# Decoder stack with cross-attention, retention, feed-forward stages and layer normalisation

A Trainium2 kernel in raw Bass, and a series of changes to it. Each change is traced through the code, then its result is given.

Sync loads weights and per-batch context by DMA. GpSimd splits fp32 operands into f32r `hi` and `lo` parts, and the tensor engine forms the printed matrix products with the three matmuls of `three`. The scalar engine applies activations and moves PSUM results into `hi` parts. The vector engine computes the maxima, the remaining `lo` parts, the gating and the normalisation statistics. Each engine runs its own instruction stream and only semaphore counts order one against another: the compute engines' attention loops over the `NB` batches are traced with Python integers at their ends and with a `Fori` register in between, and `wait_apart` follows each register-valued wait of its own with an increment of `apart`.

## The inputs

The reference program's inputs, by name, type and shape:

~~~text
x: float32 [8, 100, 512]
ctx_1024: float32 [8, 722, 512]
mask_BxS2_ik0: int32 [8, 722]
L0_attn_lmlg: float32 [512]
L0_attn_theta: float32 [512]
L0_attn_last_conv_init: float32 [512]
L0_xattn_Wq: float32 [512, 512]
L0_xattn_bq: float32 [512]
L0_xattn_Wk: float32 [512, 512]
L0_xattn_bk: float32 [512]
L0_xattn_Wv: float32 [512, 512]
L0_xattn_bv: float32 [512]
L0_xattn_Wo: float32 [512, 512]
L0_xattn_bo: float32 [512]
L0_ffn_U1: float32 [512, 128]
L0_ffn_V1: float32 [128, 2048]
L0_ffn_b1: float32 [2048]
L0_ffn_U2: float32 [2048, 128]
L0_ffn_V2: float32 [128, 512]
L0_ffn_b2: float32 [512]
L1_attn_Wq: float32 [512, 512]
L1_attn_Wk: float32 [512, 512]
L1_attn_Wv: float32 [512, 512]
L1_attn_Wo: float32 [512, 512]
L1_attn_gn_weight: float32 [512]
L1_attn_gn_bias: float32 [512]
L1_xattn_Wq: float32 [512, 512]
L1_xattn_Wkv: float32 [512, 1024]
L1_xattn_Wproj: float32 [512, 512]
L1_xattn_bproj: float32 [512]
L1_ffn_w1_w: float32 [2048, 512]
L1_ffn_w1_s: float32 [2048]
L1_ffn_w2_w: float32 [2048, 512]
L1_ffn_w2_s: float32 [2048]
L1_ffn_h1_w: float32 [2048, 2048]
L1_ffn_h1_s: float32 [2048]
L1_ffn_h2_w: float32 [2048, 2048]
L1_ffn_h2_s: float32 [2048]
L1_ffn_w3_w: float32 [512, 2048]
L1_ffn_w3_s: float32 [512]
~~~

## The kernel

This version passes the check below. Parts that the changes do not touch are left out, as marked.

~~~python
import concourse.bass as bass
from concourse import mybir
from contextlib import ExitStack
from types import SimpleNamespace
NB, T, D = 8, 100, 512
KEYS = 722
H, HD = 16, 32
P = 128
C = D // P
TOK = NB * T
HALF = TOK // 2
G = H // C
FF = 2048
M = FF // P
EPS = 1e-5
SCALE = HD ** -0.5
BLK = 1024
KA = 512
PIECES = ((0, KA), (KA, KEYS - KA))
KC = 128
NKC = -(-KEYS // KC)
PK = NKC * KC
HK = NKC // 2
RANK = 128
TAPS = NB + 1
COLUMNS = [("lmlg", C), ("theta", C), ("init", C), ("bq", C), ("bk", C), ("bv", C), ("gnw", C), ("gnb", C),
           ("b1", M), ("w1s", M), ("w2s", M), ("h1s", M), ("h2s", M), ("w3s", C)]
COL_AT = {}
for _n, _k in COLUMNS:
    COL_AT[_n] = sum(k for _, k in COLUMNS[:len(COL_AT)])
NCOL = sum(k for _, k in COLUMNS)
LN_CONV, LN_ATT0, LN_FFN0, LN_RET, LN_ATT1, LN_FFN1 = (NB * i for i in range(6))
BLOCKS = {}
# ... lines 34 to 39 left out
LN_LAST = LN_FFN1
CH_DEC, CH_ANG = 7, 16
MASKED = -1e38
LOWEST = -3e38
R_UNITS = 4 * C
def key_rows(j):
    return min(KC, KEYS - j * KC)
def decoder_kernel(nc, d):
    fp32, f32r, i32 = mybir.dt.float32, mybir.dt.float32r, mybir.dt.int32
    ACT, ALU, AX = mybir.ActivationFunctionType, mybir.AluOpType, mybir.AxisListType
    top = [-(-nc.sbuf_base // 64) * 64]
    LIMIT = nc.sbuf_usable_end
    def at(name, shape, dt):
        n = 4
        for x in shape[1:]:
            n *= x
        t = nc.alloc_sbuf_tensor_at(name, shape, dt, offset=top[0])
        top[0] += -(-n // 32) * 32
        assert top[0] <= LIMIT, (name, top[0], LIMIT)
        return t
    def pair(name, shape):
        return SimpleNamespace(hi=at(name + "_hi", shape, f32r), lo=at(name + "_lo", shape, f32r))
    ctx = ExitStack()
    with ctx:
        def sem(name):
            return ctx.enter_context(nc.semaphore(name))
# ... lines 66 to 158 left out
        def ps(name, n):
            return ctx.enter_context(nc.psum_tensor(name, [P, n], fp32))
# ... lines 161 to 175 left out
        conv_done = sem("conv_done")
        out_done = sem("out_done")
        ffn0_resid = sem("ffn0_resid")
        A = [SimpleNamespace(**{n: sem(f"{n}_{L}") for n in (
            "ctx_in0 ctx_in1 ctx_hi ctx_split k_mm k_hi k_lo v_mm v_hi v_lo q_mm q_done qs_hi qs_done "
            "s_mm maxed exped t_mm pt_hi pt_lo pv_mm o_copied rinv_done rt_mm rt_copied rb_mm o_scaled o_biased "
            "o_hi o_lo resid_done mask_in mask_done pad_done").split()}) for L in range(2)]
        F = SimpleNamespace(**{n: sem("f_" + n) for n in (
            "p_mm p_hi p_lo h_mm h_act h_hi h_lo acc_mm q_hi q_lo").split()})
        R = SimpleNamespace(**{n: sem("r_" + n) for n in (
            "tables_in q_mm q_raw rot_mm cos sin rope zero kb_hi k_ready xb_hi x_ready q_blocks v_mm v_hi v_lo s_mm "
            "decayed p_hi p_lo pv_mm g_sum g_mean g_dev g_sq g_sum2 g_eps g_root g_norm to_mm o_affine o_hi o_lo")
            .split()})
        E = SimpleNamespace(**{n: sem("e_" + n) for n in (
            "blk_used w_mm silu gated g_hi g_lo m_mm act conv_hi conv_lo").split()})
        mx_raw, apart = sem("mx_raw"), sem("apart")
        def wait(eng, s, v):
            if isinstance(v, int) and v <= 0:
                return
            eng.wait_ge(s, v)
        def wait_apart(eng, s, v):
            wait(eng, s, v)
            if not isinstance(v, int):
                eng.sem_inc(apart, 1)
        def three(out, st, mv_, first, last, n=None):
            nc.tensor.matmul(out, st[0], mv_[0], start=first, stop=False)
            nc.tensor.matmul(out, st[0], mv_[1], start=False, stop=False)
            return nc.tensor.matmul(out, st[1], mv_[0], start=False, stop=last)
        def col(name, c):
            return cols[:, COL_AT[name] + c:COL_AT[name] + c + 1]
        def cols4(name, n):
            return cols[:, COL_AT[name]:COL_AT[name] + n]
        block = ctx.enter_context(nc.Block())
        @block.sync
        def _(sp):
            def blocks(name, k0, k):
                for i in range(k0, k0 + k):
                    n = BLOCKS[name] + i
                    wait(sp, w_split, n - 1)
                    sp.dma_start(raw[:, n % 2, :], d[name][i]).then_inc(raw_in[n % 2], 16)
            def context(a, b, cs):
                for c in cs:
                    wait(sp, a.ctx_split, 4 * b + c - 1)
                    sp.dma_start(ctx_raw[:, c % 2, :], d["ctxT"][c, :, bass.ds(b * KEYS, KEYS)])\
                      .then_inc((a.ctx_in0, a.ctx_in1)[c % 2], 16)
            def attention_loads(L):
                a = A[L]
                if L == 1:
                    with nc.sync.Fori(1, NB) as b:
                        context(a, b, range(C))
                        sp.wait_ge(a.mask_done, b)
                        sp.dma_start(mask_raw[:, :], d["mask"][bass.ds(b, 1), :].broadcast_to([T, KEYS]))\
                          .then_inc(a.mask_in, 16)
                else:
                    with nc.sync.Fori(1, NB) as b:
                        context(a, b, range(C))
# ... lines 232 to 249 left out
            sp.wait_ge(F.h_mm, 2 * M)
            sp.wait_ge(F.acc_mm, 2 * M)
            for t, n in ((ctab, "cos"), (stab, "sin"), (rotm, "rotm"), (decay, "decay")):
                sp.dma_start(t[:], d[n]).then_inc(R.tables_in, 16)
            for n in ("ro", "wk1", "wv1"):
                blocks(n, 0, 2)
            sp.wait_ge(ln_in, LN_RET + NB)
            context(A[1], 0, (0, 1))
            sp.dma_start(mask_raw[:, :], d["mask"][0:1, :].broadcast_to([T, KEYS])).then_inc(A[1].mask_in, 16)
# ... lines 259 to 262 left out
            with nc.sync.Fori(0, M // 2 + 2 * M + C) as i:
                for e in range(2):
                    sp.wait_ge(w_split, 2 * i + (BLOCKS["w12"] + e - 1))
                    sp.dma_start(raw[:, e, :], d["ffn"][bass.ds(2 * i + e, 1)].rearrange("a p n -> (a p) n"))\
                      .then_inc(raw_in[e], 16)
            for b in range(NB):
                sp.wait_ge(ln_x, LN_LAST + b + 1)
                sp.dma_start(d["out"][b], x_res[:, b, :]).then_inc(out_done, 16)
            sp.wait_ge(out_done, 16 * NB)
        @block.gpsimd
        def _(pool):
            def split(name, i, hi, lo):
                n = BLOCKS[name] + i
                w = hi.shape[-1] if len(hi.shape) == 2 else hi.shape[-1] * hi.shape[-2]
                src = raw[:, n % 2, 0:w]
                if len(hi.shape) == 3:
                    src = src.rearrange("p (a b) -> p a b", a=hi.shape[1])
                wait_apart(pool, raw_in[n % 2], 16 * (n // 2 + 1))
                nc.gpsimd.tensor_copy(hi, src).then_inc(w_hi, 1)
                wait_apart(pool, w_hi, n + 1)
                nc.gpsimd.tensor_tensor(lo, src, hi, ALU.subtract).then_inc(w_split, 1)
            def split512(name, i, w):
                split(name, i, w.hi[:, 2 * i:2 * i + 2, :], w.lo[:, 2 * i:2 * i + 2, :])
            def split_context(a, b, c):
                wait_apart(pool, (a.ctx_in0, a.ctx_in1)[c % 2], 16 * (2 * b + c // 2 + 1))
                if c == 0:
                    wait_apart(pool, a.k_mm, 2 * C * b)
                nc.gpsimd.tensor_copy(cT.hi[:, c, :], ctx_raw[:, c % 2, :]).then_inc(a.ctx_hi, 1)
                wait_apart(pool, a.ctx_hi, 4 * b + c + 1)
                nc.gpsimd.tensor_tensor(cT.lo[:, c, :], ctx_raw[:, c % 2, :], cT.hi[:, c, :], ALU.subtract)\
                  .then_inc(a.ctx_split, 1)
            def split_queries(a, b):
                src = q_all[:, :, bass.ds(b * T, T)]
                wait_apart(pool, a.s_mm, H * b)
                nc.gpsimd.tensor_copy(qs.hi[:, :, :], src).then_inc(a.qs_hi, 1)
                wait_apart(pool, a.qs_hi, b + 1)
                nc.gpsimd.tensor_tensor(qs.lo[:, :, :], src, qs.hi[:, :, :], ALU.subtract).then_inc(a.qs_done, 1)
            def mask_bias(a, b):
                wait_apart(pool, a.mask_in, 16 * (b + 1))
                wait_apart(pool, a.maxed, H * b)
                nc.gpsimd.tensor_scalar(maskb[:, :], mask_raw[:, :], 0.0, MASKED, ALU.is_equal, ALU.mult)\
                  .then_inc(a.mask_done, 1)
            def root(n, s):
                wait_apart(pool, ln_mv, n + 1)
                nc.gpsimd.tensor_scalar(veps[:, s, :], mv[:, s, 1:2], EPS, None, ALU.add).then_inc(ln_eps, 1)
                wait_apart(pool, ln_eps, n + 1)
                nc.gpsimd.tensor_tensor(rstd[:, s, :], veps[:, s, :], mhalf[0:T, 0:1], ALU.pow).then_inc(ln_rstd, 1)
            def add_bias(row, b, s, n, done):
                wait_apart(pool, ln_y, n - (0 if s is None else 1))
                s = s or 0
                nc.gpsimd.tensor_tensor(resid[:, s, :], x_res[:, b, :],
                                        rows[:, row, :], ALU.add).then_inc(done, 1)
            def attention(L, row, base):
                a = A[L]
                def batch(b, last):
                    if not last:
                        for c in range(C):
                            split_context(a, b + 1, c)
                        split_queries(a, b + 1)
                        if L == 1:
                            mask_bias(a, b + 1)
                    add_bias(row, b, None, base + b, a.resid_done)
                    root(base + b, 0)
                batch(0, False)
                with nc.gpsimd.Fori(1, NB - 1) as b:
                    batch(b, False)
                batch(NB - 1, True)
# ... lines 330 to 336 left out
            split512("wv0", 1, wv)
            split_context(A[0], 0, 3)
            for i in range(2):
                split512("wq0", i, wqo)
            wait_apart(pool, small_ready, 1)
            for b in range(NB):
                root(LN_CONV + b, b % 2)
            wait_apart(pool, A[0].q_mm, 2 * C)
            for i in range(2):
                split512("wo0", i, wqo)
            wait_apart(pool, A[0].q_done, 2 * C)
            nc.gpsimd.memset(p[:, :, KEYS:PK], 0.0).then_inc(A[0].pad_done, 1)
            nc.gpsimd.memset(rinv[:, H:P], 0.0).then_inc(A[0].pad_done, 1)
            split_queries(A[0], 0)
            attention(0, 0, LN_ATT0)
            wait_apart(pool, A[0].v_mm, NKC * NB)
            wait_apart(pool, A[0].k_mm, 2 * C * NB)
            split("u1", 0, u1.hi[:, :, :], u1.lo[:, :, :])
            for i in range(2):
                sl = slice(BLK * i, BLK * (i + 1))
                split("v1", i, v1.hi[:, sl], v1.lo[:, sl])
            for i in range(2):
                sl = slice(M // 2 * i, M // 2 * (i + 1))
                split("u2", i, u2.hi[:, sl, :], u2.lo[:, sl, :])
            split("v2", 0, v2.hi[:, :], v2.lo[:, :])
            wait_apart(pool, ln_in, LN_ATT0 + NB)
            for i in range(2):
                split512("rq", i, rqo)
            wait_apart(pool, ln_x, LN_ATT0 + NB)
            for n, w in (("rk", rk), ("rv", rv)):
                for i in range(2):
                    split512(n, i, w)
            for u in range(2 * M):
                wait_apart(pool, F.h_act, u + 1)
                wait_apart(pool, F.acc_mm, u - 3)
                nc.gpsimd.tensor_copy(f_g.hi[:, u % 4, :], f_act[:, u % 4, :]).then_inc(F.h_hi, 1)
            for b in range(NB):
                add_bias(1, b, b % 2, LN_FFN0 + b, ffn0_resid)
                root(LN_FFN0 + b, b % 2)
            wait_apart(pool, F.q_lo, 2)
            nc.gpsimd.memset(qbd.hi[:].bitcast(fp32), 0.0).then_inc(R.zero, 1)
            nc.gpsimd.memset(qbd.lo[:].bitcast(fp32), 0.0).then_inc(R.zero, 1)
            wait_apart(pool, R.tables_in, 64)
            def rope_sum(u):
                m, h = u // 2 % C, u % 2
                wait_apart(pool, R.sin, u + 1)
                wait_apart(pool, R.cos, u + 1)
                nc.gpsimd.tensor_tensor(qk[u // (2 * C)][:, m, h * HALF:(h + 1) * HALF], cosx[:, u % 2, :],
                                        sinx[:, u % 2, :], ALU.add).then_inc(R.rope, 1)
            for u in range(R_UNITS):
# ... lines 387 to 400 left out
            def batch_operands(b):
                ts = bass.ds(b * T, T)
                wait_apart(pool, R.rope, R_UNITS)
                wait_apart(pool, R.s_mm, C * b)
                nc.gpsimd.tensor_copy(kb.hi[:, :, :], qk[1][:, :, ts]).then_inc(R.kb_hi, 1)
                wait_apart(pool, R.v_mm, b)
                nc.gpsimd.tensor_copy(xb.hi[:, :, :], xT.hi[:, :, ts]).then_inc(R.xb_hi, 1)
                nc.gpsimd.tensor_copy(xb.lo[:, :, :], xT.lo[:, :, ts]).then_inc(R.x_ready, 1)
                wait_apart(pool, R.kb_hi, b + 1)
                nc.gpsimd.tensor_tensor(kb.lo[:, :, :], qk[1][:, :, ts], kb.hi[:, :, :], ALU.subtract)\
                  .then_inc(R.k_ready, 1)
# ... lines 412 to 415 left out
                def p_hi(g):
                    wait_apart(pool, R.decayed, C * b + g + 1)
                    wait_apart(pool, R.pv_mm, C * b + g - 1)
                    nc.gpsimd.tensor_copy(pb.hi[:, g % 2, :], p_raw[:, g % 2, :]).then_inc(R.p_hi, 1)
# ... lines 420 to 440 left out
            retention_pool(NB, False, True)
            wait_apart(pool, ln_in, LN_RET + NB)
            for i in range(2):
                split512("wk1", i, wk)
            for i in range(2):
                split512("wv1", i, wv)
            for c in range(C):
                split_context(A[1], 0, c)
            for i in range(2):
                split512("wq1", i, wqo)
            mask_bias(A[1], 0)
            wait_apart(pool, A[1].q_mm, 2 * C)
            for i in range(2):
                split512("wo1", i, wqo)
            nc.gpsimd.memset(p[:, :, KEYS:PK], 0.0).then_inc(A[1].pad_done, 1)
            nc.gpsimd.memset(rinv[:, H:P], 0.0).then_inc(A[1].pad_done, 1)
            wait_apart(pool, A[1].q_done, 2 * C)
            split_queries(A[1], 0)
            attention(1, 2, LN_ATT1)
            def ffn_split(i, e):
                wait_apart(pool, raw_in[e], 16 * i + 16 * (BLOCKS["w12"] // 2 + 1))
                nc.gpsimd.tensor_copy(fw.hi[:, e, :], raw[:, e, :]).then_inc(w_hi, 1)
                wait_apart(pool, w_hi, 2 * i + (BLOCKS["w12"] + e + 1))
                nc.gpsimd.tensor_tensor(fw.lo[:, e, :], raw[:, e, :], fw.hi[:, e, :], ALU.subtract)\
                  .then_inc(w_split, 1)
            def split_gate(i, e):
                wait_apart(pool, E.w_mm, 4 * i + (2 * e - 2))
                ffn_split(i, e)
            def split_wide(m):
                if isinstance(m, int) and m == 0:
                    wait_apart(pool, E.w_mm, 2 * M)
                    ffn_split(M // 2, 0)
                    ffn_split(M // 2, 1)
                else:
                    wait_apart(pool, E.blk_used, m)
                    ffn_split(m + M // 2, 0)
                    wait_apart(pool, E.m_mm, 2 * m)
                    ffn_split(m + M // 2, 1)
            def gate_hi(i, q):
                wait_apart(pool, E.gated, 4 * i + q + 1)
                nc.gpsimd.tensor_copy(hid.hi[:, 2 * i + q // 2, (q % 2) * HALF:(q % 2 + 1) * HALF],
                                      gated[:, q % 2, :]).then_inc(E.g_hi, 1)
            wait_apart(pool, tx_lo, LN_ATT1 + NB)
            split_gate(0, 0)
            split_gate(0, 1)
            with nc.gpsimd.Fori(1, M // 2) as i:
                for e in range(2):
                    gate_hi(i - 1, 2 * e)
                    gate_hi(i - 1, 2 * e + 1)
                    split_gate(i, e)
            for q in range(4):
                gate_hi(M // 2 - 1, q)
            for stage, steps in enumerate((M, M, C)):
                split_wide(stage * M)
                if stage:
                    for k in range(M):
                        wait_apart(pool, E.conv_hi, (stage - 1) * M + k + 1)
                        nc.gpsimd.tensor_tensor(hid.lo[:, k, :], h_act[:, k, :], hid.hi[:, k, :], ALU.subtract)\
                          .then_inc(E.conv_lo, 1)
                with nc.gpsimd.Fori(stage * M + 1, stage * M + steps) as m:
                    split_wide(m)
            for b in range(NB):
                root(LN_FFN1 + b, b % 2)
        @block.scalar
        def _(act):
            def transposed_hi(n, b):
                act.wait_ge(tx_mm, n + 1)
                nc.scalar.activation(xT.hi[:, :, b * T:(b + 1) * T],
                                     tx_bank[n % 2][:, 0:C * T].rearrange("p (c t) -> p c t", c=C), ACT.Copy)\
                  .then_inc(tx_hi, 1)
            def queries(a, bias):
                for i in range(2 * C):
                    m, h = i // 2, i % 2
                    act.wait_ge(a.q_mm, i + 1)
                    src = psS[i % 2][:, (i // 2 % 2) * KA:(i // 2 % 2) * KA + HALF]
                    dst = q_all[:, m, h * HALF:(h + 1) * HALF]
                    if bias:
                        nc.scalar.activation(dst, src, ACT.Identity, bias=att_bq[:, m:m + 1], scale=SCALE)\
                          .then_inc(a.q_done, 1)
                    else:
                        nc.scalar.activation(dst, src, ACT.Copy, scale=SCALE).then_inc(a.q_done, 1)
            def keys_hi(L, b, g, i):
                a = A[L]
                k0, kn = PIECES[i]
                act.wait_ge(a.k_mm, 8 * b + 2 * g + i + 1)
                dst = kT.hi[:, g % 2, k0:k0 + kn]
                if L == 0:
                    nc.scalar.activation(dst, psJ[:, 0:kn], ACT.Identity, bias=col("bk", g)).then_inc(a.k_hi, 1)
                else:
                    nc.scalar.activation(dst, psJ[:, 0:kn], ACT.Copy).then_inc(a.k_hi, 1)
            def values_hi(a, b, j):
                act.wait_ge(a.v_mm, NKC * b + j + 1)
                if j == 0:
                    wait(act, a.pv_mm, H // 2 * b)
                n = key_rows(j)
                nc.scalar.activation(vv.hi[0:n, j, :], psS[j % 2][0:n, 0:D], ACT.Copy).then_inc(a.v_hi, 1)
            def attention(L):
                a = A[L]
                def exps(b, h):
                    act.wait_ge(a.maxed, H * b + h + 1)
                    src = psS[h % 2][0:T, 0:KEYS] if L == 0 else p[:, h % 2, 0:KEYS]
                    nc.scalar.activation(p[:, h % 2, 0:KEYS], src, ACT.Exp, bias=nmax[:, h % 2:h % 2 + 1],
                                         accum_out=rsum[:, h:h + 1]).then_inc(a.exped, 1)
                def probs_hi(b, h):
                    act.wait_ge(a.t_mm, H * b + h + 1)
                    pr = h // 2
                    if h % 2 == 0:
                        wait(act, a.pv_mm, H // 2 * b + pr - 1)
                    for i in range(2):
                        nc.scalar.activation(
                            pT.hi[:, pr % 2, HK * i:HK * i + HK, (h % 2) * T:(h % 2 + 1) * T],
                            psT[:, KA * i:KA * i + HK * T].rearrange("p (k t) -> p k t", k=HK), ACT.Copy)\
                          .then_inc(a.pt_hi, 1)
                def batch(b, last):
                    for t in range(H + 1):
                        if t >= 1:
                            probs_hi(b, t - 1)
                        if t < H:
                            exps(b, t)
                        g, i = t // 4 + 1, t % 4
                        if i < 2 and g < C and t < 12:
                            keys_hi(L, b, g, i)
                        if t in (14, 15) and not last:
                            keys_hi(L, b + 1, 0, t - 14)
                    if not last:
                        values_hi(a, b + 1, 0)
                        values_hi(a, b + 1, 1)
                    act.wait_ge(a.rt_mm, b + 1)
                    nc.scalar.activation(rT[:, :], psT[0:H, 0:T], ACT.Copy).then_inc(a.rt_copied, 1)
                    if not last:
                        values_hi(a, b + 1, 2)
                        values_hi(a, b + 1, 3)
                    act.wait_ge(a.o_biased if L == 0 else a.o_scaled, b + 1)
                    nc.scalar.activation(oT.hi[:, :, :], oraw[:, :, :], ACT.Copy).then_inc(a.o_hi, 1)
                    if not last:
                        values_hi(a, b + 1, 4)
                        values_hi(a, b + 1, 5)
                if L == 0:
                    act.wait_ge(A[0].pad_done, 2)
                batch(0, False)
                with nc.scalar.Fori(1, NB - 1) as b:
                    batch(b, False)
                batch(NB - 1, True)
            act.wait_ge(conv_in, 48)
            nc.scalar.activation(e1[:, :], cols4("lmlg", C), ACT.Exp).then_inc(act_chain, 1)
            act.wait_ge(dve_chain, CH_DEC)
            nc.scalar.activation(dec[:, :, :], dec[:, :, :], ACT.Exp, scale=-1.0).then_inc(act_chain, 1)
            act.wait_ge(dve_chain, CH_ANG)
# ... lines 589 to 593 left out
            for b in range(NB):
                transposed_hi(LN_CONV + b, b)
            act.wait_ge(tx_lo, NB)
            nc.scalar.activation(att_bq[:, :], cols4("bq", C), ACT.Copy, scale=SCALE).then_inc(act_chain, 1)
            act.wait_ge(act_chain, 4)
# ... lines 599 to 606 left out
            for u in range(2 * M):
                act.wait_ge(F.h_mm, u + 1)
                wait(act, F.h_lo, u - 3)
                nc.scalar.activation(f_act[:, u % 4, :], bank4b[u % 4][:, 0:HALF], ACT.Gelu_apprx_tanh,
                                     bias=col("b1", u // 2)).then_inc(F.h_act, 1)
            for h in range(2):
                act.wait_ge(F.acc_mm, 2 * M - 1 + h)
                nc.scalar.activation(f_q.hi[:, h * HALF:(h + 1) * HALF], bank4[2 * h][:, 0:HALF], ACT.Copy)\
                  .then_inc(F.q_hi, 1)
# ... lines 616 to 622 left out
            def retention_act(b, front, back):
                if front:
                    act.wait_ge(R.v_mm, b + 1)
                    wait(act, R.pv_mm, C * b)
                    nc.scalar.activation(vb.hi[:, :], psT[0:T, 0:D], ACT.Copy).then_inc(R.v_hi, 1)
# ... lines 628 to 638 left out
                retention_act(b, True, True)
            retention_act(NB, False, True)
            for b in range(NB):
                transposed_hi(LN_RET + b, b)
            for i in range(2):
                keys_hi(1, 0, 0, i)
            for j in range(NKC):
                values_hi(A[1], 0, j)
            queries(A[1], False)
            attention(1)
            for b in range(NB):
                transposed_hi(LN_ATT1 + b, b)
            def silus(i):
                for q in range(4):
                    act.wait_ge(E.w_mm, 4 * i + q + 1)
                    wait_apart(act, E.gated, 4 * i + (q - 1))
                    nc.scalar.activation(silu[:, q % 2, :], bank4[q][:, 0:HALF], ACT.Silu,
                                         scale=cols[:, bass.ds(2 * i + (COL_AT["w1s"] + q // 2), 1)])\
                      .then_inc(E.silu, 1)
            silus(0)
            with nc.scalar.Fori(1, M // 2) as i:
                silus(i)
            for stage, (name, steps, func) in enumerate((("h1s", M // 2, ACT.Gelu), ("h2s", M // 2, ACT.Gelu),
                                                         ("w3s", C // 2, ACT.Copy))):
                with nc.scalar.Fori(0, steps) as i:
                    for q in range(4):
                        wait_apart(act, E.m_mm, 4 * i + (2 * M * stage + q + 1))
                        if stage:
                            act.wait_ge(E.conv_lo, M * stage)
                        nc.scalar.activation(h_act[:, 2 * i + q // 2, (q % 2) * HALF:(q % 2 + 1) * HALF],
                                             bank4[q][:, 0:HALF], func,
                                             scale=cols[:, bass.ds(2 * i + (COL_AT[name] + q // 2), 1)])\
                          .then_inc(E.act, 1)
        @block.vector
        def _(dve):
            link = [0]
            def chain(ins):
                link[0] += 1
                ins.then_inc(dve_chain, 1)
                dve.wait_ge(dve_chain, link[0])
            def norm_stats(n, s, src):
                nc.vector.bn_stats(stats[:, s, :], src).then_inc(ln_stat, 1)
                wait_apart(dve, ln_stat, n + 1)
                nc.vector.bn_aggr(mv[:, s, :], stats[:, s, :]).then_inc(ln_mv, 1)
            def norm_apply(n, s, src, b):
                dve.wait_ge(ln_rstd, n + 1)
                nc.vector.tensor_scalar(x_res[:, b, :], src,
                                        mv[:, s, 0:1], rstd[:, s, :], ALU.subtract, ALU.mult).then_inc(ln_x, 1)
            def transposed_lo(n, b):
                dve.wait_ge(tx_hi, n + 1)
                sl = slice(b * T, (b + 1) * T)
                nc.vector.tensor_tensor(xT.lo[:, :, sl],
                                        tx_bank[n % 2][:, 0:C * T].rearrange("p (c t) -> p c t", c=C),
                                        xT.hi[:, :, sl], ALU.subtract).then_inc(tx_lo, 1)
            def keys_lo(L, b, g, i):
                a = A[L]
                k0, kn = PIECES[i]
                dve.wait_ge(a.k_hi, 8 * b + 2 * g + i + 1)
                hi, lo = kT.hi[:, g % 2, k0:k0 + kn], kT.lo[:, g % 2, k0:k0 + kn]
                if L == 0:
                    nc.vector.scalar_tensor_tensor(lo, psJ[:, 0:kn], col("bk", g), hi, ALU.add, ALU.subtract)\
                      .then_inc(a.k_lo, 1)
                else:
                    nc.vector.tensor_tensor(lo, psJ[:, 0:kn], hi, ALU.subtract).then_inc(a.k_lo, 1)
            def values_lo(a, b, j):
                dve.wait_ge(a.v_hi, NKC * b + j + 1)
                n = key_rows(j)
                nc.vector.tensor_tensor(vv.lo[0:n, j, :], psS[j % 2][0:n, 0:D], vv.hi[0:n, j, :], ALU.subtract)\
                  .then_inc(a.v_lo, 1)
            def attention(L, base):
                a = A[L]
                def head_max(b, h):
                    wait_apart(dve, a.s_mm, H * b + h + 1)
                    m = nmax[:, h % 2:h % 2 + 1]
                    if L == 0:
                        nc.vector.tensor_reduce(m, psS[h % 2][0:T, 0:KEYS], AX.X, ALU.max, negate=True)\
                          .then_inc(a.maxed, 1)
                    else:
                        if h == 0:
                            wait_apart(dve, a.mask_done, b + 1)
                        nc.vector.tensor_tensor_reduce(out=p[:, h % 2, 0:KEYS], in0=psS[h % 2][0:T, 0:KEYS],
                                                       in1=maskb[:, :], scale=1.0, scalar=LOWEST, op0=ALU.add,
                                                       op1=ALU.max, accum_out=pmax[:, h % 2:h % 2 + 1])\
                          .then_inc(mx_raw, 1)
                        dve.wait_ge(mx_raw, H * b + h + 1)
                        nc.vector.tensor_scalar(m, pmax[:, h % 2:h % 2 + 1], -1.0, None, ALU.mult)\
                          .then_inc(a.maxed, 1)
                def probs_lo(b, h):
                    pr = h // 2
                    for i in range(2):
                        dve.wait_ge(a.pt_hi, 2 * (H * b + h) + i + 1)
                        sl = (slice(None), pr % 2, slice(HK * i, HK * i + HK), slice((h % 2) * T, (h % 2 + 1) * T))
                        nc.vector.tensor_tensor(pT.lo[sl],
                                                psT[:, KA * i:KA * i + HK * T].rearrange("p (k t) -> p k t", k=HK),
                                                pT.hi[sl], ALU.subtract).then_inc(a.pt_lo, 1)
                def heads_out(b, pr):
                    dve.wait_ge(a.pv_mm, H // 2 * b + pr + 1)
                    if pr == 0:
                        wait(dve, a.o_lo, b)
                    for e in range(2):
                        g, j = divmod(2 * pr + e, G)
                        cp = nc.vector.tensor_copy(oraw[HD * j:HD * (j + 1), g, :],
                                                   psO[HD * e:HD * (e + 1), T * e:T * (e + 1)])
                    cp.then_inc(a.o_copied, 1)
                def batch(b, last):
# ... lines 744 to 765 left out
                    nc.vector.tensor_tensor(oraw[:, :, :], psT[:, 0:C * T].rearrange("p (c t) -> p c t", c=C),
                                            oraw[:, :, :], ALU.mult).then_inc(a.o_scaled, 1)
                    if L == 0:
                        dve.wait_ge(a.o_scaled, b + 1)
                        nc.vector.tensor_tensor(oraw[:, :, :], oraw[:, :, :],
                                                cols4("bv", C).unsqueeze(2).to_broadcast([P, C, T]), ALU.add)\
                          .then_inc(a.o_biased, 1)
                    if not last:
                        values_lo(a, b + 1, 3)
# ... lines 775 to 779 left out
                    dve.wait_ge(a.resid_done, b + 1)
                    dve.wait_ge(ln_in, base + b + 1)
                    dve.wait_ge(ln_x, base + b)
                    nc.vector.tensor_tensor(y[:, 0, :], psT[0:T, KA:KA + D], resid[:, 0, :], ALU.add)\
                      .then_inc(ln_y, 1)
# ... lines 785 to 793 left out
            TWO_PI = (6.28125, 1.9350051879882812e-03, 3.0199159819567e-07)
            MAGIC = 1.5 * 2.0 ** 23
            def reduce_angle(x, n):
                chain(nc.vector.tensor_scalar(n, x, 1.0 / 6.283185307179586, MAGIC, ALU.mult, ALU.add))
                chain(nc.vector.tensor_scalar(n, n, -MAGIC, None, ALU.add))
                for part in TWO_PI:
                    chain(nc.vector.scalar_tensor_tensor(x, n, -part, x, ALU.mult, ALU.add))
# ... lines 801 to 836 left out
            for b in range(NB):
                dve.wait_ge(ln_in, LN_CONV + b + 1)
                wait(dve, ln_x, LN_CONV + b - 1)
                nc.vector.tensor_copy(y[:, b % 2, :], ln_bank[b % 2][0:T, :]).then_inc(ln_y, 1)
                dve.wait_ge(ln_y, LN_CONV + b + 1)
# ... lines 842 to 850 left out
            def norm(n, b, s, src, other):
                dve.wait_ge(ln_in, n + 1)
                dve.wait_ge(ln_x, n - 1 if s is not None else n)
                s = s or 0
                nc.vector.tensor_tensor(y[:, s, :], src, other, ALU.add).then_inc(ln_y, 1)
                dve.wait_ge(ln_y, n + 1)
                norm_stats(n, s, y[:, s, :])
# ... lines 858 to 893 left out
            def query_blocks(b):
                wait(dve, R.s_mm, C * b)
                ts = bass.ds(b * T, T)
                for j in range(G):
# ... lines 898 to 908 left out
            def retention_dve(b, front, back):
                def decayed(g):
                    dve.wait_ge(R.s_mm, C * b + g + 1)
                    wait(dve, R.p_lo, C * b + g - 1)
                    nc.vector.tensor_tensor(p_raw[:, g % 2, :], bank4[g][0:T, 0:G * T],
                                            decay[:, G * g:G * (g + 1), :].rearrange("t h s -> t (h s)"), ALU.mult)\
                      .then_inc(R.decayed, 1)
                def p_lo(g):
                    dve.wait_ge(R.p_hi, C * b + g + 1)
                    nc.vector.tensor_tensor(pb.lo[:, g % 2, :], p_raw[:, g % 2, :], pb.hi[:, g % 2, :], ALU.subtract)\
                      .then_inc(R.p_lo, 1)
# ... lines 920 to 975 left out
            def gate(i, q, first=False):
                dve.wait_ge(E.silu, 4 * i + q + 1)
                if not (first and q < 2):
                    dve.wait_ge(E.g_lo, 4 * i + q - 1)
                nc.vector.scalar_tensor_tensor(gated[:, q % 2, :], bank4b[q][:, 0:HALF],
                                               cols[:, bass.ds(2 * i + (COL_AT["w2s"] + q // 2), 1)],
                                               silu[:, q % 2, :], ALU.mult, ALU.mult).then_inc(E.gated, 1)
            def gate_lo(i, q):
                dve.wait_ge(E.g_hi, 4 * i + q + 1)
                sl = (slice(None), 2 * i + q // 2, slice((q % 2) * HALF, (q % 2 + 1) * HALF))
                nc.vector.tensor_tensor(hid.lo[sl], gated[:, q % 2, :], hid.hi[sl], ALU.subtract).then_inc(E.g_lo, 1)
            def gates(i, first=False):
                for q in range(4):
                    gate(i, q, first)
                    gate_lo(i, q)
# ... lines 991 to 993 left out
            for stage in range(2):
                for k in range(M):
                    if k == 0:
                        dve.wait_ge(E.m_mm, 2 * M * (stage + 1))
                    if k == M - 1:
                        dve.wait_ge(E.act, 2 * M * (stage + 1))
                    dve.wait_ge(E.act, 2 * M * stage + 2 * k + 2)
                    nc.vector.tensor_copy(hid.hi[:, k, :], h_act[:, k, :]).then_inc(E.conv_hi, 1)
            norms(LN_FFN1, lambda b: ln_bank[b % 2][0:T, :], lambda b: x_res[:, b, :], lambda b: None)
        @block.tensor
        def _(pe):
            def keys(a, b, g, i):
                k0, kn = PIECES[i]
                wait(pe, a.k_lo, 8 * b + 2 * g + i)
                for c in range(C):
                    sl = slice(P * g, P * (g + 1))
                    mm = three(psJ[:, 0:kn], (wk.hi[:, c, sl], wk.lo[:, c, sl]),
                               (cT.hi[:, c, k0:k0 + kn], cT.lo[:, c, k0:k0 + kn]), c == 0, c == C - 1)
                mm.then_inc(a.k_mm, 1)
            def values(a, b, j):
                if j < 2:
                    wait(pe, a.exped, H * b)
                else:
                    pe.wait_ge(a.v_lo, NKC * b + j - 1)
                n, k0 = key_rows(j), KC * j
                for c in range(C):
                    mm = three(psS[j % 2][0:n, 0:D], (cT.hi[:, c, k0:k0 + n], cT.lo[:, c, k0:k0 + n]),
                               (wv.hi[:, c, :], wv.lo[:, c, :]), c == 0, c == C - 1)
                mm.then_inc(a.v_mm, 1)
            def transpose_x(n, b):
                pe.wait_ge(ln_x, n + 1)
                wait(pe, tx_lo, n - 1)
                for c in range(C):
                    mm = nc.tensor.transpose(tx_bank[n % 2][:, c * T:(c + 1) * T], x_res[:, b, c * P:(c + 1) * P],
                                             ident[0:T, 0:T])
                mm.then_inc(tx_mm, 1)
            def queries(a, w):
                for i in range(2 * C):
                    m, h = i // 2, i % 2
                    wait(pe, a.q_done, i - 3)
                    out = psS[i % 2][:, (i // 2 % 2) * KA:(i // 2 % 2) * KA + HALF]
                    for c in range(C):
                        sl, tk = slice(P * m, P * (m + 1)), slice(h * HALF, (h + 1) * HALF)
                        mm = three(out, (w.hi[:, c, sl], w.lo[:, c, sl]), (xT.hi[:, c, tk], xT.lo[:, c, tk]),
                                   c == 0, c == C - 1)
                    mm.then_inc(a.q_mm, 1)
            def attention(L, base):
                a = A[L]
                def scores(b, h):
# ... lines 1043 to 1047 left out
                    if h < 2:
                        pe.wait_ge(a.v_lo, NKC * (b + 1))
                    else:
                        pe.wait_ge(a.exped, H * b + h - 1)
                    rows_ = slice(HD * j, HD * (j + 1))
                    for k0, kn in PIECES:
                        mm = three(psS[h % 2][0:T, k0:k0 + kn], (qs.hi[rows_, g, :], qs.lo[rows_, g, :]),
                                   (kT.hi[rows_, g % 2, k0:k0 + kn], kT.lo[rows_, g % 2, k0:k0 + kn]), True, True)
                    mm.then_inc(a.s_mm, 1)
                def transposes(b, h):
                    pe.wait_ge(a.exped, H * b + h + 1)
                    wait(pe, a.pt_lo, 2 * (H * b + h))
                    if h == 0:
                        wait(pe, ln_y, base + b)
                    for k in range(NKC):
                        mm = nc.tensor.transpose(psT[:, KA * (k // HK) + T * (k % HK):KA * (k // HK) + T * (k % HK) + T],
                                                 p[:, h % 2, KC * k:KC * (k + 1)], ident[0:T, 0:T])
                    mm.then_inc(a.t_mm, 1)
                def weighted(b, pr):
                    pe.wait_ge(a.pt_lo, 2 * (H * b + 2 * pr + 2))
                    wait(pe, a.o_copied, H // 2 * b + pr)
                    fs = slice(2 * HD * pr, 2 * HD * (pr + 1))
                    for k in range(NKC):
                        n = key_rows(k)
                        mm = three(psO[0:2 * HD, 0:2 * T], (vv.hi[0:n, k, fs], vv.lo[0:n, k, fs]),
                                   (pT.hi[0:n, pr % 2, k, :], pT.lo[0:n, pr % 2, k, :]), k == 0, k == NKC - 1)
                    mm.then_inc(a.pv_mm, 1)
                def batch(b, last):
# ... lines 1076 to 1105 left out
                    for c in range(C):
                        mm = three(psT[0:T, KA:KA + D], (oT.hi[:, c, :], oT.lo[:, c, :]),
                                   (wqo.hi[:, c, :], wqo.lo[:, c, :]), c == 0, c == C - 1)
                    mm.then_inc(ln_in, 1)
                    if not last:
                        values(a, b + 1, 5)
                pe.wait_ge(w_split, BLOCKS[("wo0", "wo1")[L]] + 2)
                batch(0, False)
                with nc.tensor.Fori(1, NB - 1) as b:
# ... lines 1115 to 1302 left out
def kernel(**inputs):
# ... lines 1304 to 1308 left out
    def halves(w):
        return np.ascontiguousarray(feats(w, D).reshape(P, 2, BLK).transpose(1, 0, 2))
    def tiles(w):
        o, i = w.shape
        return w.reshape(o // P, P, i // P, P).transpose(0, 3, 2, 1)
    def padded(w):
        out = np.zeros((1, P, BLK), w.dtype)
        out[0, :, :w.shape[1]] = w
        return out
# ... lines 1318 to 1352 left out
    emb = np.tile(np.arange(T, dtype=np.float32)[None, :] * freq[:, None], (P // len(freq), 1))
# ... lines 1354 to 1363 left out
    for n, a in arrays.items():
        d[n[:-5]] = nc.dram_tensor(n, a.shape, mybir.dt.from_np(a.dtype), kind="ExternalInput").ap()
    d["out"] = nc.dram_tensor("out_dram", (NB, T, D), mybir.dt.float32, kind="ExternalOutput").ap()
# ... lines 1367 to 1370 left out
~~~

## The check

Each version is built for the chip and then run in the instruction-level simulator with its race detector on. The run must end, and the outputs must be finite and agree with the reference within bounds. A version can fail by a data race (a PSUM bank conflict among them), a semaphore race, a deadlock, NaN or inf, wrong values, a read of memory that it has not written, or a refusal by the build. The simulator fills memory that was never written with NaN and refuses most reads of bytes that still belong to an earlier tile.

## Change 1, to the kernel above

This one passes the check and is taken as given; a later change starts from it.

~~~diff
--- before.py
+++ after.py
@@ -188,7 +188,7 @@
             .split()})
         E = SimpleNamespace(**{n: sem("e_" + n) for n in (
             "blk_used w_mm silu gated g_hi g_lo m_mm act conv_hi conv_lo").split()})
-        mx_raw, apart = sem("mx_raw"), sem("apart")
+        mx_raw = sem("mx_raw")
         def wait(eng, s, v):
             if isinstance(v, int) and v <= 0:
                 return
@@ -196,7 +196,7 @@
         def wait_apart(eng, s, v):
             wait(eng, s, v)
             if not isinstance(v, int):
-                eng.sem_inc(apart, 1)
+                eng.wait_ge(s, 1)
         def three(out, st, mv_, first, last, n=None):
             nc.tensor.matmul(out, st[0], mv_[0], start=first, stop=False)
             nc.tensor.matmul(out, st[0], mv_[1], start=False, stop=False)
~~~

## Change 2, to the kernel above

~~~diff
--- before.py
+++ after.py
@@ -715,7 +715,7 @@
                           .then_inc(a.maxed, 1)
                     else:
                         if h == 0:
-                            wait_apart(dve, a.mask_done, b + 1)
+                            dve.wait_ge(a.mask_done, b + 1)
                         nc.vector.tensor_tensor_reduce(out=p[:, h % 2, 0:KEYS], in0=psS[h % 2][0:T, 0:KEYS],
                                                        in1=maskb[:, :], scale=1.0, scalar=LOWEST, op0=ALU.add,
                                                        op1=ALU.max, accum_out=pmax[:, h % 2:h % 2 + 1])\
~~~

In the second attention layer's `head_max`, the change replaces `wait_apart` on `mask_done` with a plain `dve.wait_ge`, so no increment of `apart` follows that wait. Two things are to be checked: whether the register-valued waits on `s_mm` and `mask_done` both hold before `tensor_tensor_reduce` reads `psS` and `maskb`, and whether no wait anywhere depends on the number of increments `apart` receives.

In the loop, `head_max(b, 0)` first runs `wait_apart(dve, a.s_mm, H * b + h + 1)`, which the diff leaves alone, and then `dve.wait_ge(a.mask_done, b + 1)`. At `b` = 1 the counts are 17 and 2. `s_mm` rises on the last matmul of a head's scores, after both `PIECES` of 512 and 210 columns, and `mask_done` rises on the `tensor_scalar` that writes `maskb`. `mask_bias` for batch 0 gives 1 and for batch 1 gives 2. It overwrites `maskb` for batch `b` only after `a.maxed` reaches `H * b`, which is 16 maxima per earlier batch. `tensor_tensor_reduce` follows both waits in the vector engine's stream, so `psS` and `maskb` are ready and stay whole.

`apart` is named where it is created and in `eng.sem_inc(apart, 1)`, which comes after `wait(eng, s, v)` has already held the engine. The register loop now raises it once less per trip. `wait` and `wait_ge` are handed producers' counters such as `s_mm`, `mask_done` and `raw_in`, so a smaller `apart` total delays nothing.

Verdict: it passes the check.

Result: the version passed the check.

## Change 3, on top of change 1

~~~diff
--- before.py
+++ after.py
@@ -458,17 +458,17 @@
             split_queries(A[1], 0)
             attention(1, 2, LN_ATT1)
             def ffn_split(i, e):
-                wait_apart(pool, raw_in[e], 16 * i + 16 * (BLOCKS["w12"] // 2 + 1))
+                pool.wait_ge(raw_in[e], 16 * i + 16 * (BLOCKS["w12"] // 2 + 1))
                 nc.gpsimd.tensor_copy(fw.hi[:, e, :], raw[:, e, :]).then_inc(w_hi, 1)
-                wait_apart(pool, w_hi, 2 * i + (BLOCKS["w12"] + e + 1))
+                pool.wait_ge(w_hi, 2 * i + (BLOCKS["w12"] + e + 1))
                 nc.gpsimd.tensor_tensor(fw.lo[:, e, :], raw[:, e, :], fw.hi[:, e, :], ALU.subtract)\
                   .then_inc(w_split, 1)
             def split_gate(i, e):
-                wait_apart(pool, E.w_mm, 4 * i + (2 * e - 2))
+                wait(pool, E.w_mm, 4 * i + (2 * e - 2))
                 ffn_split(i, e)
             def split_wide(m):
                 if isinstance(m, int) and m == 0:
-                    wait_apart(pool, E.w_mm, 2 * M)
+                    pool.wait_ge(E.w_mm, 2 * M)
                     ffn_split(M // 2, 0)
                     ffn_split(M // 2, 1)
                 else:
@@ -715,7 +715,7 @@
                           .then_inc(a.maxed, 1)
                     else:
                         if h == 0:
-                            wait_apart(dve, a.mask_done, b + 1)
+                            dve.wait_ge(a.mask_done, b + 1)
                         nc.vector.tensor_tensor_reduce(out=p[:, h % 2, 0:KEYS], in0=psS[h % 2][0:T, 0:KEYS],
                                                        in1=maskb[:, :], scale=1.0, scalar=LOWEST, op0=ALU.add,
                                                        op1=ALU.max, accum_out=pmax[:, h % 2:h % 2 + 1])\
~~~

The change uses plain waits in `ffn_split`, `split_gate`, the first branch of `split_wide`, and `head_max`'s wait on `mask_done`, without the trailing constant wait. Two things are to be checked: whether the adjacent register waits on `E.w_mm` and `raw_in[e]` both hold before `fw.hi` is overwritten, and whether `s_mm` and `mask_done` have both reached their counts before `tensor_tensor_reduce` reads `psS` and `maskb`.

`split_gate(i, e)` waits on `E.w_mm` for `4 * i + (2 * e - 2)`: at `i` = 1 that is 2 for `e` = 0 and 4 for `e` = 1. `wait` drops only the integers -2 and 0 of pass 0. `ffn_split` then waits on `raw_in[e]`, a different counter, raised by 16 for each load. The Trainium skill's page "DMA: Bandwidth & Descriptors" states that only the full 16 means the data has landed. Sync reloads slot `e` only after `w_split` counts the previous block there, so two loads never share the counter in flight. The `tensor_copy` into `fw.hi` follows both waits in GpSimd's FIFO, and `w_hi` still separates it from the subtraction. Both conditions hold before the overwrite; the first branch of `split_wide` keeps its integer count of 32.

`head_max` keeps `wait_apart` on `s_mm`, and its `mask_done` wait now stands alone. At `b` = 1 the stream asks for `s_mm` >= 17, `s_mm` >= 1, `mask_done` >= 2. The score matmuls and the write of `maskb` raise these, so `tensor_tensor_reduce` reads finished data.

Verdict: it passes the check.

Result: the version passed the check.

## Change 4, on top of change 3

~~~diff
--- before.py
+++ after.py
@@ -472,15 +472,15 @@
                     ffn_split(M // 2, 0)
                     ffn_split(M // 2, 1)
                 else:
-                    wait_apart(pool, E.blk_used, m)
+                    pool.wait_ge(E.blk_used, m)
                     ffn_split(m + M // 2, 0)
-                    wait_apart(pool, E.m_mm, 2 * m)
+                    pool.wait_ge(E.m_mm, 2 * m)
                     ffn_split(m + M // 2, 1)
             def gate_hi(i, q):
-                wait_apart(pool, E.gated, 4 * i + q + 1)
+                pool.wait_ge(E.gated, 4 * i + q + 1)
                 nc.gpsimd.tensor_copy(hid.hi[:, 2 * i + q // 2, (q % 2) * HALF:(q % 2 + 1) * HALF],
                                       gated[:, q % 2, :]).then_inc(E.g_hi, 1)
-            wait_apart(pool, tx_lo, LN_ATT1 + NB)
+            pool.wait_ge(tx_lo, LN_ATT1 + NB)
             split_gate(0, 0)
             split_gate(0, 1)
             with nc.gpsimd.Fori(1, M // 2) as i:
~~~

The change replaces `wait_apart` with plain waits on `E.blk_used` and `E.m_mm` in `split_wide`, on `E.gated` in `gate_hi`, and on `tx_lo`. Two things are to be checked: whether the adjacent register waits on `E.blk_used` or `E.m_mm` and on `raw_in` are both enforced before `fw` is overwritten, and whether `gate_hi` reads `gated` only after `E.gated` reaches its count.

In `split_wide` the register `m` starts at `stage * M + 1`, so `E.blk_used` is asked for at least 1 and `E.m_mm` for at least 2; the integer calls in the `else` branch use `m` = 16 and 32. None is nonpositive, so `pool.wait_ge` issues the same counts `wait` did. Next, `ffn_split(m + M // 2, e)` waits on `raw_in[e]` for `16 * i + 16 * (BLOCKS["w12"] // 2 + 1)` with `i = m + 8`. The stream reads `E.blk_used`, `raw_in[0]`, copy into `fw.hi[:, 0, :]`, and later `E.m_mm`, `raw_in[1]`, copy into `fw.hi[:, 1, :]`. Each copy follows two waits on two different semaphores in a strict FIFO, so both are enforced before the overwrite.

`gate_hi(i, q)` waits for `E.gated` at `4 * i + q + 1`, the value that `gate` for that same unit produces on completion, and then copies `gated[:, q % 2, :]`. The smallest register count is 1. `gate` reuses a slot only after `E.g_lo` counts the unit two earlier, whose `gate_lo` waited for its `E.g_hi`. The copy therefore reads the finished slot. `tx_lo` keeps its integer count of 40.

Verdict: it passes the check.

Result: the version passed the check.
